# A change to a kernel

A Trainium2 kernel in Tile for eight cores. Each change is traced through the code before it is run; then its result is given, and at the end why.

## The inputs

From the reference program:

~~~python
kernel_name = 'mk_seq_preln_d1_jaxref_r4_bbb792'
~~~

The reference program's inputs, by name, type and shape, before any split over the cores:

~~~text
L0_attn_x: bfloat16 [1, 2048, 512]
L0_attn_ln1_g: bfloat16 [512]
L0_attn_ln1_b: bfloat16 [512]
L0_attn_ln2_g: bfloat16 [512]
L0_attn_ln2_b: bfloat16 [512]
L0_attn_tm_decay: bfloat16 [512]
L0_attn_tm_first: bfloat16 [512]
L0_attn_tm_mk: bfloat16 [1, 1, 512]
L0_attn_tm_mv: bfloat16 [1, 1, 512]
L0_attn_tm_mr: bfloat16 [1, 1, 512]
L0_attn_Wk: bfloat16 [512, 512]
L0_attn_Wv: bfloat16 [512, 512]
L0_attn_Wr: bfloat16 [512, 512]
L0_attn_Wo: bfloat16 [512, 512]
L0_attn_cm_mk: bfloat16 [1, 1, 512]
L0_attn_cm_mr: bfloat16 [1, 1, 512]
L0_attn_Wkey: bfloat16 [2048, 512]
L0_attn_Wval: bfloat16 [512, 2048]
L0_attn_Wcr: bfloat16 [512, 512]
L0_ffn_w_gate_up: bfloat16 [4096, 512]
L0_ffn_w_down: bfloat16 [512, 2048]
~~~

## The kernel

This version passes the check below.

~~~python
import numpy as np
import concourse.bass as bass
from concourse import mybir
from concourse.libnrt import PhysicalAddress, get_dma_mask_from_physical, logical_to_physical_core_id
from concourse.masks import make_identity
DT = mybir.dt.bfloat16
F32 = mybir.dt.float32
ALU = mybir.AluOpType
ACTF = mybir.ActivationFunctionType
EPS = 1e-5
G8 = [list(range(8))]
def input_shard_spec():
    return {}
def core_rank_and_root(arm):
    rank = arm.logical % 8
    root = logical_to_physical_core_id(arm.logical - rank, arm.node_id_4, trn_type="TRN2")
    return rank, PhysicalAddress.from_phys(root), get_dma_mask_from_physical(arm.pa.phys, root)
def kernel(tc, ins, outs):
    nc = tc.nc
    x = ins["L0_attn_x"]
    out = outs[0]
    with (
        tc.sbuf_pool(name="const", bufs=1) as cp,
        tc.sbuf_pool(name="wts", bufs=1) as wp,
        tc.sbuf_pool(name="acts", bufs=1) as ap,
        tc.sbuf_pool(name="work", bufs=2) as kp,
        tc.psum_pool(name="ps", bufs=8) as pp,
    ):
        ident = cp.tile([128, 128], DT, name="ident")
        make_identity(nc, ident[:])
        pid = nc.partition_id()
        def psum(name, shape=(128, 512), dt=F32):
            return pp.tile(list(shape), dt, name=name, tag="ps")
        mask_d = nc.inline_tensor(
            np.concatenate([np.zeros((1, 128)), np.ones((7, 128))]).astype(np.float32), name="mask_c"
        )
        xh = ap.tile([2, 512], DT, name="xh")
        xt = [ap.tile([128, 512], DT, name=f"x{h}") for h in range(2)]
        names = [["ln1_g", "ln1_b", "tm_mr", "tm_mv"], ["ln2_g", "ln2_b", "cm_mk", "cm_mr"]]
        prm = [cp.tile([16, 128], DT, name=f"prm{s}") for s in range(2)]
        def load_params(eng, s):
            for i, n in enumerate(names[s]):
                v = ins["L0_attn_" + n]
                v = v[:] if len(v.shape) == 1 else v[0, 0, :]
                eng.dma_start(out=prm[s][4 * i : 4 * i + 4, :], in_=v.rearrange("(c p) -> c p", p=128))
        nc.scalar.preload_act_table_set("silu_and_others")
        load_params(nc.scalar, 0)
        nc.sync.dma_start(out=xt[0][:], in_=x[0, bass.ds(pid * 256, 128), :])
        nc.sync.dma_start(out=xh[:], in_=x[0, bass.ds(((pid + 7) & 7) * 256 + 254, 2), :])
        nc.sync.dma_start(out=xt[1][:], in_=x[0, bass.ds(pid * 256 + 128, 128), :])
        mask = cp.tile([128, 1], F32, name="mask")
        nc.gpsimd.dma_start(out=mask[:], in_=mask_d[bass.ds(pid, 1), :].rearrange("a p -> p a"))
        load_params(nc.gpsimd, 1)
        nhalf = cp.tile([128, 1], F32, name="nhalf")
        nc.vector.memset(nhalf[:], -0.5)
        avg = cp.tile([128, 128], F32, name="avg")
        nc.vector.memset(avg[:], 1.0 / 512)
        warm = psum("warm")
        def warm_up(n):
            for i in range(n):
                nc.tensor.matmul(warm[:, 0:128], ident[:], ident[:], start=True, stop=True)
        def wt(name, src, rows, cols):
            t = wp.tile([128, cols // 128, rows], DT, name=name)
            nc.sync.dma_start_transpose(out=t[:], in_=src)
            return t
        wr = wt("wr", ins["L0_attn_Wr"][:, :], 512, 512)
        wv = wt("wv", ins["L0_attn_Wv"][:, :], 512, 512)
        wo = wt("wo", ins["L0_attn_Wo"][:, :], 512, 512)
        wkey = [wt(f"wkey{j}", ins["L0_attn_Wkey"][1024 * j : 1024 * j + 1024, :], 1024, 512) for j in range(2)]
        wcr = wt("wcr", ins["L0_attn_Wcr"][:, :], 512, 512)
        wval = [wt(f"wval{j}", ins["L0_attn_Wval"][:, 1024 * j : 1024 * j + 1024], 512, 1024) for j in range(2)]
        wg, wu = [], []
        for j in range(2):
            wg.append(wt(f"wg{j}", ins["L0_ffn_w_gate_up"][1024 * j : 1024 * j + 1024, :], 1024, 512))
            wu.append(wt(f"wu{j}", ins["L0_ffn_w_gate_up"][2048 + 1024 * j : 2048 + 1024 * j + 1024, :], 1024, 512))
        wd = [wt(f"wd{j}", ins["L0_ffn_w_down"][:, 1024 * j : 1024 * j + 1024], 512, 1024) for j in range(2)]
        ET = mybir.EngineType
        with tc.manual_schedule(engines={ET.PE, ET.DVE, ET.Activation, ET.Pool}):
            par, parm, mixb = [None] * 2, [None] * 2, [None] * 2
            def params(s):
                pps = psum("pps", (128, 16), DT)
                nc.tensor.transpose(pps[:], prm[s][:], ident[0:16, 0:16])
                mixb[s] = [None, None]
                return pps
            def keep_params(s, pps):
                par[s] = cp.tile([128, 16], F32, name=f"par{s}")
                nc.scalar.copy(par[s][:], pps[:])
            def mix_weights(s, i):
                mixb[s][i] = cp.tile([128, 4, 129], DT, name=f"mixb{s}{i}")
                nc.scalar.copy(
                    mixb[s][i][:], par[s][:, 8 + 4 * i : 12 + 4 * i].unsqueeze(2).to_broadcast([128, 4, 129])
                )
            def masked_params(s):
                parm[s] = cp.tile([128, 8], F32, name=f"parm{s}")
                nc.vector.tensor_scalar(parm[s][:], par[s][:, 0:8], mask[:], None, ALU.mult)
            def aggregate(st, n, nm):
                mv = kp.tile([128, 2], F32, name=f"mv{nm}")
                nc.vector.bn_aggr(mv[:n], st[:n].rearrange("p a b -> p (a b)"))
                return mv
            def moments(srcs, n, nm):
                st = kp.tile([128, len(srcs), 6], F32, name=f"st{nm}")
                for i, src in enumerate(srcs):
                    nc.vector.bn_stats(st[:n, i, :], src)
                return aggregate(st, n, nm)
            def stats(srcs, n, e, nm):
                return finish_stats(moments(srcs, n, nm), n, e, nm)
            def finish_stats(mv, n, e, nm):
                ve = kp.tile([128, 1], F32, name=f"ve{nm}")
                rs = kp.tile([128, 1], F32, name=f"rs{nm}")
                nc.vector.tensor_scalar(ve[:n], mv[:n, 1:2], e, None, ALU.add)
                nc.gpsimd.tensor_tensor(rs[:n], ve[:n], nhalf[:n], ALU.pow)
                return mv, rs
            def first_scale(mv, n, nm):
                ve = kp.tile([128, 1], F32, name=f"ve{nm}")
                rs = [kp.tile([128, 1], F32, name=f"rs{nm}{i}") for i in range(2)]
                nc.vector.tensor_scalar(ve[:n], mv[:n, 1:2], 1.0 + EPS, EPS * EPS, ALU.mult, ALU.add)
                nc.gpsimd.tensor_tensor(rs[0][:n], ve[:n], nhalf[:n], ALU.pow)
                return rs
            def second_scale(rs, mv, n, nm):
                ve = kp.tile([128, 1], F32, name=f"vf{nm}")
                nc.vector.tensor_scalar(ve[:n], mv[:n, 1:2], 0.25, 0.25 * EPS, ALU.mult, ALU.add)
                nc.gpsimd.tensor_tensor(rs[1][:n], ve[:n], nhalf[:n], ALU.pow)
            def act_moments(src, n, nm):
                junk = kp.tile([128, 512], F32, name=f"jk{nm}")
                tot = kp.tile([128, 1], F32, name=f"tot{nm}")
                neg = kp.tile([128, 1], F32, name=f"neg{nm}")
                ssq = kp.tile([128, 1], F32, name=f"ssq{nm}")
                mv = kp.tile([128, 2], F32, name=f"mv{nm}")
                nc.scalar.activation(junk[:n], src, ACTF.Identity, accum_out=tot[:n])
                nc.vector.tensor_scalar(neg[:n], tot[:n], -1.0 / 512, None, ALU.mult)
                nc.scalar.activation(junk[:n], src, ACTF.Square, bias=neg[:n], accum_out=ssq[:n])
                return tot, ssq, mv
            def act_moments_end(tot, ssq, mv, n):
                nc.vector.tensor_scalar(mv[:n, 1:2], ssq[:n], 1.0 / 512, None, ALU.mult)
                nc.vector.tensor_scalar(mv[:n, 0:1], tot[:n], 1.0 / 512, None, ALU.mult)
            def neg_mean(mv, rs, n, i, nm):
                t = kp.tile([128, 1], F32, name=f"nm{nm}")
                nc.vector.scalar_tensor_tensor(t[:n], mv[:n, 0:1], -1.0, rs[i][:n], ALU.mult, ALU.mult)
                return t
            def affine(dst, src, n, nmr, rs, i):
                nc.scalar.activation(dst, src, ACTF.Identity, bias=nmr[:n], scale=rs[i][:n])
            def normed(src, n, mv, rs, nm):
                z = kp.tile([128, 512], DT, name=f"z{nm}")
                nc.vector.tensor_scalar(z[:n], src, mv[:n, 0:1], rs[:n], ALU.subtract, ALU.mult)
                return z
            def flip(z, n):
                if n < 128:
                    zp = psum("zph", (128, 4, 2), DT)
                    for k in range(4):
                        nc.tensor.transpose(zp[:, k, 0:n], z[0:n, 128 * k : 128 * k + 128], ident[0:n, 0:n])
                    return zp
                zps = [psum("zp", (128, 2, 128), DT) for _ in range(2)]
                for k in range(4):
                    nc.tensor.transpose(zps[k // 2][:, k % 2, :], z[:, 128 * k : 128 * k + 128], ident[:])
                return zps
            def put(dst, c0, zps, s, between=()):
                if s is None:
                    nc.vector.tensor_copy(dst[:, 0:2, c0 : c0 + 128], zps[0][:])
                    nc.scalar.copy(dst[:, 2:4, c0 : c0 + 128], zps[1][:])
                    return
                p = par[s]
                todo = list(between)
                for k in (0, 2, 1, 3):
                    d, zk, g, b = dst[:, k, c0 : c0 + 128], zps[k // 2][:, k % 2, :], p[:, k : k + 1], p[:, 4 + k : 5 + k]
                    if k < 2:
                        nc.vector.tensor_scalar(d, zk, g, b, ALU.mult, ALU.add)
                        if todo:
                            todo.pop(0)()
                    else:
                        nc.scalar.activation(d, zk, ACTF.Identity, bias=b, scale=g)
            def cols(t, s, j, n):
                return t[s][:, 4 * j : 4 * j + 4].unsqueeze(2).to_broadcast([128, 4, n])
            def diff(d, h, c0, n):
                nc.vector.tensor_tensor(d[:, :, c0 : c0 + n], h[:, :, c0 + 1 : c0 + n + 1], h[:, :, c0 : c0 + n], ALU.subtract)
            def mix(dst, h, d, c0, n, mb, between=None):
                t = kp.tile([128, 4, 129], DT, name="mixt")
                nc.vector.tensor_tensor(t[:, :, 0:n], d[:, :, c0 : c0 + n], mb[:, :, 0:n], ALU.mult)
                if between:
                    between()
                nc.vector.tensor_tensor(dst[:, :, c0 : c0 + n], t[:, :, 0:n], h[:, :, c0 : c0 + n], ALU.add)
            hT = ap.tile([128, 4, 258], DT, name="hT")
            dT = ap.tile([128, 4, 257], DT, name="dT")
            mvT = ap.tile([128, 4, 257], DT, name="mvT")
            mrT = ap.tile([128, 4, 257], DT, name="mrT")
            rvT = ap.tile([128, 4, 257], DT, name="rvT")
            x0 = [ap.tile([128, 512], DT, name=f"x0_{h}") for h in range(3)]
            h2T = ap.tile([128, 4, 257], DT, name="h2T")
            d2T = ap.tile([128, 4, 256], DT, name="d2T")
            mkT = ap.tile([128, 4, 256], DT, name="mkT")
            mcT = ap.tile([128, 4, 256], DT, name="mcT")
            x2 = [ap.tile([128, 512], F32, name=f"x2_{h}") for h in range(2)]
            xx2 = [ap.tile([128, 512], F32, name=f"xx2_{h}") for h in range(2)]
            def proj(w, m, c0, n, nm, between=None):
                pss = [psum(nm, (128, 2, 256)) for _ in range(2)]
                for b in range(4):
                    if b == 2 and between:
                        between()
                    for k in range(4):
                        nc.tensor.matmul(
                            pss[b // 2][:, b % 2, 0:n],
                            w[:, k, 128 * b : 128 * b + 128],
                            m[:, k, c0 : c0 + n],
                            start=k == 0,
                            stop=k == 3,
                        )
                return pss
            def gate_r(rps, n, q):
                th = kp.tile([128, 2, 129], DT, name=f"th{q}")
                nc.scalar.activation(th[:, :, 0:n], rps[q][:, :, 0:n], ACTF.Tanh, scale=0.5)
                return [th]
            def gated(ths, vps, c0, n, between=None):
                for q in range(2):
                    if q and between:
                        between()
                    nc.vector.scalar_tensor_tensor(
                        rvT[:, 2 * q : 2 * q + 2, c0 : c0 + n], ths[q][:, :, 0:n], 1.0, vps[q][:, :, 0:n], ALU.add, ALU.mult
                    )
            def out_proj(h):
                c0 = 1 + 128 * h
                ops = [psum("op", (128, 256)) for _ in range(2)]
                for i in range(2):
                    f = slice(256 * i, 256 * i + 256)
                    nc.tensor.matmul(ops[i][:], ident[:], x0[h][:, f], start=True, stop=False)
                    for k in range(4):
                        nc.tensor.matmul(ops[i][:], rvT[:, k, c0 : c0 + 128], wo[:, k, f], start=False, stop=k == 3)
                return ops
            def ln2_moments(h, ops, st, i):
                nc.vector.bn_stats(st[:, i, :], ops[i][:])
                nc.scalar.copy(x2[h][:, 256 * i : 256 * i + 256], ops[i][:])
            warm_up(24)
            m0 = moments([xt[0][:]], 128, "a0")
            r0 = first_scale(m0, 128, "a0")
            toth, ssqh, mh = act_moments(xh[:], 2, "ah")
            keep_params(0, params(0))
            st1 = kp.tile([128, 1, 6], F32, name="sta1")
            nc.vector.bn_stats(st1[:, 0, :], xt[1][:])
            warm_up(14)
            z = normed(xt[0][:], 128, m0, r0[0], "a")
            zps = flip(z, 128)
            act_moments_end(toth, ssqh, mh, 2)
            rh = first_scale(mh, 2, "ah")
            m1 = aggregate(st1, 128, "a1")
            r1 = first_scale(m1, 128, "a1")
            warm_up(12)
            z = kp.tile([128, 512], DT, name="zh")
            def halo_columns():
                nc.vector.tensor_scalar(z[:2], xh[:], mh[:2, 0:1], rh[0][:2], ALU.subtract, ALU.mult)
            th0 = kp.tile([128, 4, 2], F32, name="th0")
            masked_params(0)
            put(hT, 2, zps, 0, [halo_columns])
            zph = flip(z, 2)
            warm_up(20)
            mix_weights(0, 0)
            nc.vector.tensor_tensor(th0[:], zph[:], cols(parm, 0, 0, 2), ALU.mult)
            second_scale(r0, m0, 128, "a0")
            nc.vector.tensor_tensor(hT[:, :, 0:2], th0[:], cols(parm, 0, 1, 2), ALU.add)
            diff(dT, hT, 0, 129)
            second_scale(rh, mh, 2, "ah")
            nm0 = neg_mean(m0, r0, 128, 1, "0")
            mix_weights(0, 1)
            mix(mrT, hT, dT, 0, 129, mixb[0][0])
            affine(x0[0][:], xt[0][:], 128, nm0, r0, 1)
            z = normed(xt[1][:], 128, m1, r1[0], "a")
            box = []
            rps0 = proj(wr, mrT, 0, 129, "rp", lambda: box.append(flip(z, 128)))
            zps = box[0]
            mix(mvT, hT, dT, 0, 129, mixb[0][1])
            nmh = neg_mean(mh, rh, 2, 1, "h")
            second_scale(r1, m1, 128, "a1")
            vps0 = proj(wv, mvT, 0, 129, "vp")
            ths0 = gate_r(rps0, 129, 0)
            put(hT, 130, zps, 0)
            ths0 += gate_r(rps0, 129, 1)
            affine(x0[2][:2], xh[:], 2, nmh, rh, 1)
            pps1 = params(1)
            diff(dT, hT, 129, 128)
            nm1 = neg_mean(m1, r1, 128, 1, "1")
            keep_params(1, pps1)
            affine(x0[1][:], xt[1][:], 128, nm1, r1, 1)
            t1 = kp.tile([128, 4, 129], DT, name="mixt")
            nc.vector.tensor_tensor(t1[:, :, 0:128], dT[:, :, 129:257], mixb[0][0][:, :, 0:128], ALU.mult)
            gated(ths0, vps0, 0, 129)
            nc.vector.tensor_tensor(mrT[:, :, 129:257], t1[:, :, 0:128], hT[:, :, 129:257], ALU.add)
            opA = out_proj(0)
            x0hp = flip(x0[2], 2)
            rps1 = proj(wr, mrT, 129, 128, "rp")
            ohp = psum("ohp", (128, 4))
            for b in range(4):
                for k in range(4):
                    nc.tensor.matmul(
                        ohp[:, b : b + 1], wo[:, k, 128 * b : 128 * b + 128], rvT[:, k, 0:1], start=k == 0, stop=k == 3
                    )
            stA = kp.tile([128, 2, 6], F32, name="stb0")
            mix(mvT, hT, dT, 129, 128, mixb[0][1], lambda: ln2_moments(0, opA, stA, 0))
            ln2_moments(0, opA, stA, 1)
            x0hT = kp.tile([128, 4], F32, name="x0hT")
            nc.vector.tensor_copy(x0hT[:], x0hp[:, :, 1])
            mA, rA = finish_stats(aggregate(stA, 128, "b0"), 128, 4 * EPS, "b0")
            x2h = kp.tile([128, 4], F32, name="x2h")
            sumh = kp.tile([128, 1], F32, name="sumh")
            meanh = psum("meanh", (128, 1))
            varh = psum("varh", (128, 1))
            dh = kp.tile([128, 4], F32, name="dh")
            sqh = kp.tile([128, 4], F32, name="sqh")
            ssh = kp.tile([128, 1], F32, name="ssh")
            zA = normed(x2[0][:], 128, mA, rA, "b")
            nc.vector.scalar_tensor_tensor(x2h[:], ohp[:], 1.0, x0hT[:], ALU.mult, ALU.add, accum_out=sumh[:])
            box = []
            def flip_and_mean():
                box.append(flip(zA, 128))
                nc.tensor.matmul(meanh[:], avg[:], sumh[:], start=True, stop=True)
            vps1 = proj(wv, mvT, 129, 128, "vp", flip_and_mean)
            zps = box[0]
            ths1 = gate_r(rps1, 128, 0) + gate_r(rps1, 128, 1)
            put(h2T, 1, zps, 1)
            nc.vector.tensor_scalar(dh[:], x2h[:], meanh[:], None, ALU.subtract)
            masked_params(1)
            nc.vector.scalar_tensor_tensor(sqh[:], dh[:], 1.0, dh[:], ALU.mult, ALU.mult, accum_out=ssh[:])
            nc.tensor.matmul(varh[:], avg[:], ssh[:], start=True, stop=True)
            mix_weights(1, 0)
            vareh = kp.tile([128, 1], F32, name="vareh")
            rsh = kp.tile([128, 1], F32, name="rsh")
            gated(ths1, vps1, 129, 128, lambda: nc.vector.tensor_scalar(vareh[:], varh[:], 4 * EPS, None, ALU.add))
            nc.gpsimd.tensor_tensor(rsh[:], vareh[:], nhalf[:], ALU.pow)
            opB = out_proj(1)
            nc.vector.scalar_tensor_tensor(sqh[:], dh[:], rsh[:], parm[1][:, 0:4], ALU.mult, ALU.mult)
            nc.vector.tensor_tensor(h2T[:, :, 0], sqh[:], parm[1][:, 4:8], ALU.add)
            diff(d2T, h2T, 0, 128)
            mix(mkT, h2T, d2T, 0, 128, mixb[1][0])
            stB = kp.tile([128, 2, 6], F32, name="stb1")
            for i in range(2):
                ln2_moments(1, opB, stB, i)
            mB, rB = finish_stats(aggregate(stB, 128, "b1"), 128, 4 * EPS, "b1")
            mix_weights(1, 1)
            mix(mcT, h2T, d2T, 0, 128, mixb[1][1])
            zB = normed(x2[1][:], 128, mB, rB, "b")
            kkT = ap.tile([128, 16, 256], DT, name="kkT")
            thc = [ap.tile([128, 512], F32, name=f"thc{h}") for h in range(2)]
            def key(h, j, late=None):
                for q in range(2):
                    kps = psum("kps")
                    for b4 in range(4):
                        b = 4 * q + b4
                        for k in range(4):
                            nc.tensor.matmul(
                                kps[:, 128 * b4 : 128 * b4 + 128],
                                wkey[j][:, k, 128 * b : 128 * b + 128],
                                mkT[:, k, 128 * h : 128 * h + 128],
                                start=k == 0,
                                stop=k == 3,
                            )
                    bb = 8 * j + 4 * q
                    if q and late:
                        late()
                    nc.scalar.activation(
                        kkT[:, bb : bb + 4, 128 * h : 128 * h + 128], kps[:].rearrange("p (b t) -> p b t", b=4), ACTF.Silu
                    )
            def recept(h):
                cps = psum("cps")
                for k in range(4):
                    nc.tensor.matmul(cps[:], mcT[:, k, 128 * h : 128 * h + 128], wcr[:, k, :], start=k == 0, stop=k == 3)
                nc.scalar.activation(thc[h][:], cps[:], ACTF.Tanh, scale=0.5)
            y = [ap.tile([128, 512], F32, name=f"y{h}") for h in range(2)]
            z3T = ap.tile([128, 4, 256], DT, name="z3T")
            def value(h, between=None):
                vps = psum("vps")
                for k in range(16):
                    if k == 13 and between:
                        between()
                    nc.tensor.matmul(
                        vps[:], kkT[:, k, 128 * h : 128 * h + 128], wval[k // 8][:, k % 8, :], start=k == 0, stop=k == 15
                    )
                return vps
            def ln3(h, vps):
                sk = kp.tile([128, 512], F32, name="sk")
                nc.vector.scalar_tensor_tensor(sk[:], thc[h][:], 1.0, vps[:], ALU.add, ALU.mult)
                nc.vector.scalar_tensor_tensor(y[h][:], sk[:], 0.5, xx2[h][:], ALU.mult, ALU.add)
                mv, rs = stats([y[h][:]], 128, EPS, "c%d" % h)
                return normed(y[h][:], 128, mv, rs, "c")
            key(0, 0, lambda: put(h2T, 129, flip(zB, 128), 1))
            diff(d2T, h2T, 128, 128)
            mix(mkT, h2T, d2T, 128, 128, mixb[1][0])
            key(0, 1)
            recept(0)
            mix(mcT, h2T, d2T, 128, 128, mixb[1][1])
            for h in range(2):
                nc.vector.scalar_tensor_tensor(xx2[h][:], x2[h][:], 0.5, xt[h][:], ALU.mult, ALU.add)
            key(1, 0)
            key(1, 1)
            vA = value(0)
            recept(1)
            zA = ln3(0, vA)
            vB = value(1, lambda: put(z3T, 0, flip(zA, 128), None))
            zB = ln3(1, vB)
            aT = ap.tile([128, 16, 256], DT, name="aT")
            def gated_up(h, j):
                for q in range(2):
                    gps = psum("gps")
                    ups = psum("ups")
                    for ps, w in ((gps, wg[j]), (ups, wu[j])):
                        for b4 in range(4):
                            b = 4 * q + b4
                            for k in range(4):
                                nc.tensor.matmul(
                                    ps[:, 128 * b4 : 128 * b4 + 128],
                                    w[:, k, 128 * b : 128 * b + 128],
                                    z3T[:, k, 128 * h : 128 * h + 128],
                                    start=k == 0,
                                    stop=k == 3,
                                )
                    sg = kp.tile([128, 512], DT, name="sg")
                    nc.scalar.activation(sg[:], gps[:], ACTF.Silu)
                    bb = 8 * j + 4 * q
                    nc.vector.tensor_tensor(
                        aT[:, bb : bb + 4, 128 * h : 128 * h + 128],
                        sg[:].rearrange("p (b t) -> p b t", b=4),
                        ups[:].rearrange("p (b t) -> p b t", b=4),
                        ALU.mult,
                    )
            pieces = [(0, 0, 512), (1, 0, 256), (1, 256, 256)]
            ov = out[0, :, :].rearrange("(r h p) f -> h p r f", r=8, h=2)
            every = [ap.tile([128, 8, n], DT, name=f"every{i}") for i, (h, c, n) in enumerate(pieces)]
            def down(h, c, n):
                dps = psum("dps")
                for k in range(16):
                    nc.tensor.matmul(
                        dps[:, 0:n],
                        aT[:, k, 128 * h : 128 * h + 128],
                        wd[k // 8][:, k % 8, c : c + n],
                        start=k == 0,
                        stop=k == 15,
                    )
                res = ap.tile([128, n], DT, name=f"res{h}{c}")
                nc.vector.tensor_tensor(res[:], dps[:, 0:n], y[h][:, c : c + n], ALU.add)
                return res
            gated_up(0, 0)
            zps = flip(zB, 128)
            put(z3T, 128, zps, None)
            gated_up(0, 1)
            gated_up(1, 0)
            res = [down(*pieces[0])]
            gated_up(1, 1)
            res += [down(*p) for p in pieces[1:]]
            with tc.collective(replica_groups=G8, shared_outs=[e[:] for e in every], sems=len(every)) as cc:
                for arm in tc.SwitchCoreId([ET.Pool, ET.SP]):
                    rank, root, engines = core_rank_and_root(arm)
                    for i, r in enumerate(res):
                        cc.remote_dma(
                            every[i][:, rank, :],
                            r[:],
                            remote_sem=cc.sems[i],
                            pid=root.pnc,
                            routing_id=root.rid,
                            dma_engine_mask=engines,
                        )
                    if rank == 0:
                        for i, (h, c, n) in enumerate(pieces):
                            arrivals = 0
                            for q in range(8):
                                src = logical_to_physical_core_id(arm.logical + q, arm.node_id_4, trn_type="TRN2")
                                arrivals += bin(get_dma_mask_from_physical(src, root.phys)).count("1")
                            cc.wait_inc(cc.sems[i], arrivals, acquire=[every[i][:]])
                            nc.sync.dma_start(out=ov[h][:, :, c : c + n], in_=every[i][:])
~~~

## The check

Each version is built for the chip and then run in the instruction-level simulator with its race detector on. The run must end, and the outputs must be finite and agree with the reference within bounds. A version can fail by a data race, a semaphore race, a deadlock, NaN or inf, wrong values, a read of memory that it has not written, or a refusal by the build. The simulator fills memory that was never written with NaN and refuses most reads of bytes that still belong to an earlier tile. Tile gives a tile its slot at its first write; tiles of one tag take their slots in the order in which the code first writes them, while other ready work may be reordered; a deadlock over slots is found when the kernel is built. The race detector takes semaphore waits and drains, with what follows from them, as order. Queue order serves between TensorE's matmuls and transposes, except in the row-tile case below; on another engine it does not order a compute instruction's write after an earlier compute instruction's read, whatever the distance. It also counts as data races, when nothing orders them, two engines on one PSUM bank and 32-partition quadrant, reads included; two matmuls from different row tiles of one tiling mode into one bank and quadrant; and two Pool instructions in which different Q7 cores both read or both write the same 16 partitions, the cores being counted from each operand's start partition. A wait on an engine's compute instruction covers its earlier compute instructions. Most reads of SBUF or PSUM bytes last written under another tensor's name are refused, padding included.

## Change 1, to the kernel above

~~~diff
--- before.py
+++ after.py
@@ -283,19 +283,12 @@
             nc.vector.tensor_tensor(mrT[:, :, 129:257], t1[:, :, 0:128], hT[:, :, 129:257], ALU.add)
             opA = out_proj(0)
             x0hp = flip(x0[2], 2)
-            rps1 = proj(wr, mrT, 129, 128, "rp")
             ohp = psum("ohp", (128, 4))
             for b in range(4):
                 for k in range(4):
                     nc.tensor.matmul(
                         ohp[:, b : b + 1], wo[:, k, 128 * b : 128 * b + 128], rvT[:, k, 0:1], start=k == 0, stop=k == 3
                     )
-            stA = kp.tile([128, 2, 6], F32, name="stb0")
-            mix(mvT, hT, dT, 129, 128, mixb[0][1], lambda: ln2_moments(0, opA, stA, 0))
-            ln2_moments(0, opA, stA, 1)
-            x0hT = kp.tile([128, 4], F32, name="x0hT")
-            nc.vector.tensor_copy(x0hT[:], x0hp[:, :, 1])
-            mA, rA = finish_stats(aggregate(stA, 128, "b0"), 128, 4 * EPS, "b0")
             x2h = kp.tile([128, 4], F32, name="x2h")
             sumh = kp.tile([128, 1], F32, name="sumh")
             meanh = psum("meanh", (128, 1))
@@ -303,35 +296,52 @@
             dh = kp.tile([128, 4], F32, name="dh")
             sqh = kp.tile([128, 4], F32, name="sqh")
             ssh = kp.tile([128, 1], F32, name="ssh")
-            zA = normed(x2[0][:], 128, mA, rA, "b")
+            x0hT = kp.tile([128, 4], F32, name="x0hT")
+            stA = kp.tile([128, 2, 6], F32, name="stb0")
+            mix(mvT, hT, dT, 129, 128, mixb[0][1], lambda: ln2_moments(0, opA, stA, 0))
+            ln2_moments(0, opA, stA, 1)
+            nc.vector.tensor_copy(x0hT[:], x0hp[:, :, 1])
+            mA = aggregate(stA, 128, "b0")
             nc.vector.scalar_tensor_tensor(x2h[:], ohp[:], 1.0, x0hT[:], ALU.mult, ALU.add, accum_out=sumh[:])
-            box = []
-            def flip_and_mean():
-                box.append(flip(zA, 128))
-                nc.tensor.matmul(meanh[:], avg[:], sumh[:], start=True, stop=True)
-            vps1 = proj(wv, mvT, 129, 128, "vp", flip_and_mean)
-            zps = box[0]
-            ths1 = gate_r(rps1, 128, 0) + gate_r(rps1, 128, 1)
-            put(h2T, 1, zps, 1)
+            mA, rA = finish_stats(mA, 128, 4 * EPS, "b0")
+            rps1 = proj(
+                wr, mrT, 129, 128, "rp", lambda: nc.tensor.matmul(meanh[:], avg[:], sumh[:], start=True, stop=True)
+            )
             nc.vector.tensor_scalar(dh[:], x2h[:], meanh[:], None, ALU.subtract)
             masked_params(1)
             nc.vector.scalar_tensor_tensor(sqh[:], dh[:], 1.0, dh[:], ALU.mult, ALU.mult, accum_out=ssh[:])
-            nc.tensor.matmul(varh[:], avg[:], ssh[:], start=True, stop=True)
+            zA = normed(x2[0][:], 128, mA, rA, "b")
+            box = []
+            def flip_and_var():
+                nc.tensor.matmul(varh[:], avg[:], ssh[:], start=True, stop=True)
+                box.append(flip(zA, 128))
+            ths1 = gate_r(rps1, 128, 0) + gate_r(rps1, 128, 1)
             mix_weights(1, 0)
+            vps1 = proj(wv, mvT, 129, 128, "vp", flip_and_var)
+            zps = box[0]
             vareh = kp.tile([128, 1], F32, name="vareh")
             rsh = kp.tile([128, 1], F32, name="rsh")
-            gated(ths1, vps1, 129, 128, lambda: nc.vector.tensor_scalar(vareh[:], varh[:], 4 * EPS, None, ALU.add))
+            nc.vector.tensor_scalar(vareh[:], varh[:], 4 * EPS, None, ALU.add)
             nc.gpsimd.tensor_tensor(rsh[:], vareh[:], nhalf[:], ALU.pow)
+            put(h2T, 1, zps, 1)
+            gated(
+                ths1,
+                vps1,
+                129,
+                128,
+                lambda: nc.vector.scalar_tensor_tensor(
+                    sqh[:], dh[:], rsh[:], parm[1][:, 0:4], ALU.mult, ALU.mult
+                ),
+            )
             opB = out_proj(1)
-            nc.vector.scalar_tensor_tensor(sqh[:], dh[:], rsh[:], parm[1][:, 0:4], ALU.mult, ALU.mult)
             nc.vector.tensor_tensor(h2T[:, :, 0], sqh[:], parm[1][:, 4:8], ALU.add)
+            mix_weights(1, 1)
             diff(d2T, h2T, 0, 128)
             mix(mkT, h2T, d2T, 0, 128, mixb[1][0])
             stB = kp.tile([128, 2, 6], F32, name="stb1")
             for i in range(2):
                 ln2_moments(1, opB, stB, i)
             mB, rB = finish_stats(aggregate(stB, 128, "b1"), 128, 4 * EPS, "b1")
-            mix_weights(1, 1)
             mix(mcT, h2T, d2T, 0, 128, mixb[1][1])
             zB = normed(x2[1][:], 128, mB, rB, "b")
             kkT = ap.tile([128, 16, 256], DT, name="kkT")
~~~

### Trace

1. The hunks, in order.
   - Hunk 1 removes `rps1 = proj(wr, mrT, 129, 128, "rp")` from before `ohp`, so two PSUM tiles of tag "ps" move later. It also moves the `stA`/`mix(mvT…)`/`ln2_moments`/`x0hT`/`finish_stats` lines down.
   - Hunk 2a moves the `x0hT` and `stA` declarations. It splits the statistics into `mA = aggregate(stA…)`, then the `x2h` sum, then `finish_stats(mA…)`.
   - Hunk 2b runs `rps1` with the `meanh` matmul as its `between`. `dh`, `masked_params(1)` and `sqh`/`ssh` follow, then `zA`.
   - Hunk 2c replaces `flip_and_mean` by `flip_and_var` (`varh` first, then the flip) inside `vps1`. The gates and `mix_weights(1, 0)` now precede `vps1`.
   - Hunk 2d moves `vareh` out of `gated`, places `put(h2T, 1, zps, 1)` after it, and moves the second `sqh` write into `gated` as its `between`.
   - Hunk 2e moves `mix_weights(1, 1)` before `diff(d2T, h2T, 0, 128)`.

2. PSUM slots: does some first write on TensorE need a slot whose reader waits for later TensorE work? Counting first writes from the start: warm 1, pps0 2, zp 3 and 4, zph 5, rp0[0] 6, zp 7 and 8 (`flip` runs at b == 2), rp0[1] 9, vp0 10 and 11, pps1 12, opA 13 and 14, x0hp 15. The new part is ohp 16, rp1[0] 17, meanh 18, rp1[1] 19, vp1[0] 20, varh 21, zp 22 and 23, vp1[1] 24, opB 25 and 26. With eight slots taken in turn:
   - 16 needs 8, read by the earlier `put(hT, 130, …)`.
   - 17 needs 9 (rp0[1], read by `gate_r`).
   - 18 and 19 need 10 and 11 (vp0, read by `gated(ths0…)`, on which opA already depends).
   - 20 needs 12 (`keep_params(1, pps1)`).
   - 21 and 22 need 13 and 14, read by `bn_stats` and `nc.scalar.copy` in `ln2_moments`.
   - 23 needs 15, read by `nc.vector.tensor_copy(x0hT[:], x0hp[:, :, 1])`.
   - 24 needs 16, read by the `x2h` instruction.
   - 25 and 26 need 17 (gate) and 18 (`dh`).
   
   Every reader stands earlier in its queue than anything that waits for the new tile. Slots taken from a free list are no tighter, since at most eight are ever needed by this count.

3. Queue cycles around `meanh`. VectorE runs the `mix(mvT…)` multiply, `bn_stats` of opA[0], the mix add, `bn_stats` of opA[1], the `x0hT` copy, the aggregate, then `x2h` with `accum_out=sumh[:]`. These need opA, x0hp and ohp, all issued on TensorE before rp1. TensorE runs rp1[0], needing only `mrT`, then `meanh` needing `sumh`, then rp1[1]. VectorE next issues `ve`, then `dh`, which waits for `meanh`. No arrow points back, so this section makes progress.

4. Cycles around `varh`. TensorE issues blocks b = 0 and 1 of vp1[0], then `varh` needing `ssh`, then the flip needing `zA`. VectorE issues `dh`, `masked_params(1)`, the first `sqh` with `accum_out=ssh[:]`, then `normed`. `zA` needs `x2[0]` from two ScalarE copies, and `rA` from Pool fed by `ve`. The ScalarE copies come before `gate_r(rps1, …)`. ScalarE then waits for rp1, whose last piece waits only for `sumh`. Next, VectorE's `vareh` waits for `varh`, which TensorE has issued before the flip and vp1[1]. The chain is acyclic.

5. Are accumulation groups broken by the inserted matmul? In `proj` the blocks b = 0 and 1 both finish with `stop=k == 3` before `between()` runs at b == 2. `meanh`, `varh` and the zp tiles are separate tiles of whole banks. Per the Trainium skill's PSUM page, a first matmul clears bits and not data, within its own 2 KiB bank and quadrants. The complete sums of block 0 survive block 1's start in the same bank, and the four `ohp` columns likewise. All of this is TensorE order without row tiles.

6. PSUM shared by two engines: `ln2_moments(0, opA, stA, i)` has VectorE and ScalarE read one tile; the accesses are tracked and serialized on the bank. `meanh`, `varh`, `ohp` and x0hp each have VectorE as sole reader, and rp1 has ScalarE. A VectorE op may take one PSUM tensor: `x2h` reads `ohp` from PSUM and `x0hT` from SBUF. `dh` takes `meanh` as a pointer scalar, which does not count as a tensor. Operand kinds are legal.

7. The two `sqh` writes: does the second meet the first still in flight? The second now lies inside `gated`, between q = 0 and q = 1. It follows `vareh`, which waits for the `varh` matmul, which waits for `ssh` from the first instruction. It also waits for `rsh` on Pool. So the first is complete, and no read of `sqh` lies between. The reader `h2T[:, :, 0]` comes after the second write.

8. Sources read earlier than before: `parm[1]` is written by `masked_params(1)` ahead of the second `sqh`, from `par[1]`, which `keep_params(1, pps1)` wrote long before. `put(h2T, 1, zps, 1)` also needs `par[1]`, present. `rsh` is written by the Pool `pow` before `gated`. `vareh` is written in full, [128, 1]. `mixb[1][1]` is now written before its use in `mix(mcT…)`, and `mixb[1][0]` before `mix(mkT…)`. `mixb[1]` was set to a list by `params(1)`. Nothing is read unwritten.

9. Python names: `mA = aggregate(...)` gives a tile and `finish_stats` returns `(mv, rs)`, so `mA, rA = finish_stats(mA, …)` holds. `box` is rebound before `flip_and_var` is called, and `zps = box[0]` follows the `proj`. `gated` calls its `between` only at q = 1.

10. Rotating work tiles. "mixt" is written in the order mrT, mvT, t1, mvT, mkT, mcT, mkT, mcT, as before. "th0" holds the halo tile, then ths0's and ths1's first. The halo's reader precedes `diff(dT, hT, 0, 129)`, and everything `rps1` uses follows from that. "zb" still has `zA`, then `zB`. The two Pool `pow` instructions work on [128, 1] operands from partition 0, so each core keeps its own 16 partitions.

11. Values: `sumh`, mean, variance with `4 * EPS`, scale and bias keep their formulas. `diff(d2T, h2T, 0, 128)` still follows both `put` and the column-0 write. Nothing numerical changes but timing.

12. The riskiest new access is the `meanh` matmul between the halves of `rps1`, closed by `x2h` depending only on opA, x0hp and ohp, all issued earlier. Next is the second `sqh` write, closed by the wait of `vareh` on `varh`. No fault was found; the forecast is a pass.

Verdict before the run: it passes the check (chance of passing: 90 in 100).

### Result

The version passed the check.

## Why change 1 passed

A near version read memory that it had not written, or went out of bounds:

~~~text
concourse.bass_interp.WorkerFailure: Worker process crashed during simulation: 1 (exit code 1), 2 (exit code 1), 3 (exit code 1), 4 (exit code 1), 5 (exit code 1), 6 (exit code 1), 7 (exit code 1), 8 (exit code 1)
Worker 1 raised RuntimeError: Attempt to read data for sbuf tensor sumh_448 (id: 84) accessed memory that's uninitialized
(The other workers' errors are in this exception's `raised`, and on stderr.)
~~~

From that version to this one:

~~~diff
--- before.py
+++ after.py
@@ -298,7 +298,4 @@
             ssh = kp.tile([128, 1], F32, name="ssh")
             x0hT = kp.tile([128, 4], F32, name="x0hT")
-            rps1 = proj(
-                wr, mrT, 129, 128, "rp", lambda: nc.tensor.matmul(meanh[:], avg[:], sumh[:], start=True, stop=True)
-            )
             stA = kp.tile([128, 2, 6], F32, name="stb0")
             mix(mvT, hT, dT, 129, 128, mixb[0][1], lambda: ln2_moments(0, opA, stA, 0))
@@ -308,4 +305,7 @@
             nc.vector.scalar_tensor_tensor(x2h[:], ohp[:], 1.0, x0hT[:], ALU.mult, ALU.add, accum_out=sumh[:])
             mA, rA = finish_stats(mA, 128, 4 * EPS, "b0")
+            rps1 = proj(
+                wr, mrT, 129, 128, "rp", lambda: nc.tensor.matmul(meanh[:], avg[:], sumh[:], start=True, stop=True)
+            )
             nc.vector.tensor_scalar(dh[:], x2h[:], meanh[:], None, ALU.subtract)
             masked_params(1)
~~~

The change moves the `meanh` matmul, the only reader of `sumh`, into the middle of `rps1 = proj(wr, mrT, 129, 128, "rp", …)`. The riskiest point is where that call stands relative to the instruction that fills `sumh`, `nc.vector.scalar_tensor_tensor(x2h[:], ohp[:], …, accum_out=sumh[:])`.

Tile derives its waits from the accesses in the order in which the code writes them. In the passing version the `x2h` line comes first, so the matmul receives a read-after-write dependence on `sumh`. The order also makes no cycle: `x2h` needs `ohp` and `x0hT` (from `x0hp`), both issued on TensorE before `rps1`.

In the near version the same `proj` call stood above `stA`, hence above `x2h`. The lambda runs at b == 2 inside that call, so the matmul was recorded before any write of `sumh`. Nothing made it wait for the sum; the later write could only be ordered after the read. The message names `sumh_448` as uninitialized, and the two hunks only move this call from above the writer to below it.

The deciding rule is dependence by code order, from the description of Tile's dependence tracking, with the check's refusal of unwritten reads shown by the message. In the kernel before the change, `flip_and_mean` was called from `vps1`, after the `x2h` line. A chip run of either version: not run.

The trace in hindsight. Step 3 decided it: it places `x2h` with `accum_out=sumh[:]` before `meanh` on a path that needs only opA, x0hp and ohp, "all issued on TensorE before rp1". Step 8 asks about reads of unwritten bytes without naming `sumh`; step 3 carries that answer. The slot count of step 2, recounted from 1 to 26, holds, as do the orders in steps 3, 4 and 7. Step 2's remark that slots "taken from a free list are no tighter" is a guess about the allocator; the run settles only that this build found no deadlock.

To carry over. When a matmul passed as a callback moves with the call that runs it, check that the instruction writing its operand, an `accum_out=` included, still stands earlier in the code, then that this writer needs nothing issued after the matmul.
